# A change to a kernel

A Trainium2 kernel in raw Bass. Each change is traced through the code before it is run; then its result is given, and at the end why.

## The inputs

From the reference program:

~~~python
kernel_name = 'mk_vit_tower_cls_d2_tok_img512_r4_6244b1'
~~~

The reference program's inputs, by name, type and shape:

~~~text
x: float32 [32, 3, 64, 64]
cls_tok: float32 [1, 1, 128]
L0_tok_W: float32 [128, 768]
L0_tok_b: float32 [128]
L0_attn_wq: complex64 [8, 16, 16]
L0_attn_wk: complex64 [8, 16, 16]
L0_attn_wv: complex64 [8, 16, 16]
L0_attn_w1: complex64 [128, 128]
L0_attn_w2: complex64 [128, 128]
L0_attn_gn_scale: float32 [128]
L0_attn_gn_bias: float32 [128]
L0_ffn_gate_w: float32 [8, 128]
L0_ffn_gate_b: float32 [8]
L0_ffn_sw1: float32 [2, 512, 128]
L0_ffn_sb1: float32 [2, 512]
L0_ffn_sw2: float32 [2, 128, 512]
L0_ffn_sb2: float32 [2, 128]
L0_ffn_rw1: float32 [8, 512, 128]
L0_ffn_rb1: float32 [8, 512]
L0_ffn_rw2: float32 [8, 128, 512]
L0_ffn_rb2: float32 [8, 128]
L1_attn_w_qkv: float32 [128, 1536]
L1_attn_b_qkv: float32 [1536]
L1_attn_th1: float32 [8, 8]
L1_attn_th2: float32 [8, 8]
L1_attn_w_out: float32 [512, 128]
L1_attn_b_out: float32 [128]
L1_ffn_Wg: float32 [128, 32]
L1_ffn_W1: float32 [32, 128, 128]
L1_ffn_b1: float32 [32, 128]
L1_ffn_W2: float32 [32, 128, 128]
L1_ffn_b2: float32 [32, 128]
~~~

## The kernel

This version passes the check below. Parts that the changes do not touch are left out, as marked.

~~~python
from contextlib import ExitStack
import numpy as np
import concourse.bass as bass
from concourse import mybir
F32 = mybir.dt.float32
I32 = mybir.dt.int32
U32 = mybir.dt.uint32
F32R = mybir.dt.float32r
BF16 = mybir.dt.bfloat16
ALU = mybir.AluOpType
ACT = mybir.ActivationFunctionType
AX = mybir.AxisListType
B, S, D = 32, 17, 128
T = B * S
IMGS = 7
GT = IMGS * S
G = -(-T // GT)
KC = 6
H, E16 = 8, 16
EA, FF, FC = 10, 512, 4
NS = 2
ER = EA - NS
WR = 2 * ER + NS
DH = 64
HALF = T // 2
HC = 4
EM = 32
CAP = int(np.ceil(1.25 * 2 * T / EM))
SLOTS = CAP + CAP % 2
CHUNK = 8
QS = EM // CHUNK
CW = CHUNK * SLOTS
PAIR = 2 * SLOTS
FAR = 64
TURN_BANK = (5, 5, 5, 0)
RSQRT_SEED = 0x5F3759DF
V_BANKS = (4, 7, 3, 6)
EPS = 1e-5
def rows(g):
    return min(GT, T - g * GT)
def cols(g):
    return slice(g * GT, g * GT + rows(g))
def build(nc, dram, out):
    with ExitStack() as ctx:
        def sb(name, shape, dt=F32):
            return ctx.enter_context(nc.sbuf_tensor(name, shape, dt))
        def sb_in(scope, name, shape, dt=F32):
            return scope.enter_context(nc.sbuf_tensor(name, shape, dt))
        def sem(name):
            return ctx.enter_context(nc.semaphore(name))
        ps = ctx.enter_context(nc.psum_tensor("ps", [128, 8, 512], F32))
        ident = sb("ident", [128, 128])
# ... lines 53 to 73 left out
        before = sb("before", [GT, GT], BF16)
# ... lines 75 to 128 left out
        with ExitStack() as retention:
# ... lines 130 to 134 left out
            gn_scale = sb_in(retention, "gn_scale", [GT, D])
            gn_bias = sb_in(retention, "gn_bias", [GT, D])
            decay = sb_in(retention, "decay", [GT, 4, 2, GT])
            kT = sb_in(retention, "kT", [128, 2, T])
            qab = sb_in(retention, "qab", [128, 4, T])
            vg = sb_in(retention, "vg", [GT, G, 3 * D])
            sd = sb_in(retention, "sd", [GT, 2, 4, 2, 2, GT])
            y = sb_in(retention, "y", [GT, G, D])
            yc = sb_in(retention, "yc", [GT, G, D])
            gate = sb_in(retention, "gate", [GT, G, D])
            gate_s = sb_in(retention, "gate_s", [GT, G, D])
            gate_o = sb_in(retention, "gate_o", [GT, G, D])
            gn_sum = sb_in(retention, "gn_sum", [GT, G * H])
            gn_rstd = sb_in(retention, "gn_rstd", [GT, G * H])
            gn_tmp = sb_in(retention, "gn_tmp", [GT, G * H])
            zT = sb_in(retention, "zT", [128, T])
            sign = sb_in(retention, "sign", [128, 1])
            embed_ind = sb_in(retention, "embed_ind", [2, GT])
            embed_rows = sb_in(retention, "embed_rows", [2, D])
        with ExitStack() as hidden0:
            hid = sb_in(hidden0, "hid", [128, 2, FC, T])
            hid_hi = sb_in(hidden0, "hid_hi", [128, 2, FC, T], F32R)
            hid_lo = sb_in(hidden0, "hid_lo", [128, 2, FC, T], F32R)
            xT_hi = sb_in(hidden0, "xT_hi", [128, T], F32R)
            xT_lo = sb_in(hidden0, "xT_lo", [128, T], F32R)
# ... lines 160 to 189 left out
        rstd_ready = sem("rstd_ready")
        stats_ready = sem("stats_ready")
        aggr_ready = sem("aggr_ready")
        xn_turned = sem("xn_turned")
        xT_ready = sem("xT_ready")
        proj_done = sem("proj_done")
        proj_out = sem("proj_out")
        vg_done = sem("vg_done")
        vg_out = sem("vg_out")
        s_done = sem("s_done")
        s_out = sem("s_out")
        y_done = sem("y_done")
        y_out = sem("y_out")
        gexp_ready = sem("gexp_ready")
        gexp1_ready = sem("gexp1_ready")
        grecip_ready = sem("grecip_ready")
        pool_step = sem("pool_step")
        gates_ready = sem("gates_ready")
        z_ready = sem("z_ready")
        z_turned = sem("z_turned")
        zT_ready = sem("zT_ready")
        ret_done = sem("ret_done")
        logits_done = sem("logits_done")
        shifted = sem("shifted")
        exp_ready = sem("exp_ready")
# ... lines 215 to 281 left out
        def here(eng, *names):
            for n in names:
                eng.wait_ge(loaded[n], 16)
        def halves(ap):
            return ap.rearrange("p (a n) -> p a n", a=2)
        @blk.sync
        def _(sp):
            def load(name, dst, src):
                sp.dma_start(dst, src).then_inc(loaded[name], 16)
            load("patch_w", patch_w[:], dram["patch_w"])
            for c in range(KC):
# ... lines 293 to 339 left out
        def _(pool):
            def load(name, dst, src):
                pool.dma_start(dst, src).then_inc(loaded[name], 16)
            nc.gpsimd.memset(h[:, G - 1, :], 0.0)
            nc.gpsimd.memset(vg[:, G - 1, :], 0.0)
# ... lines 345 to 350 left out
            nc.gpsimd.memset(minus_half[:], -0.5)
            nc.gpsimd.memset(w_rows[:].bitcast(F32), 1.0).then_inc(zeroed, 1)
            load("embed_rows", embed_rows[:], dram["embed_rows"])
            load("embed_ind", embed_ind[:], dram["embed_ind"])
# ... lines 355 to 357 left out
            def rstd(nth):
                for g in range(G):
                    pool.wait_ge(var_ready, nth * G + g + 1)
                    nc.gpsimd.tensor_tensor(ln_rstd[:, g:g + 1], ln_var[:, g:g + 1], minus_half[:],
                                            ALU.pow).then_inc(rstd_ready, 1)
            pool.wait_ge(zeroed, 1)
            rstd(0)
            load("pair_sel", pair_sel[:], dram["pair_sel"])
            load("before", before[:], dram["before"])
            load("ones", ones[:], dram["ones"])
            pool.wait_ge(gexp_ready, 1)
            nc.gpsimd.tensor_scalar(gate[:], gate[:], 1.0, None, ALU.add).then_inc(gexp1_ready, 1)
            pool.wait_ge(grecip_ready, 1)
            nc.gpsimd.tensor_tensor(gate[:], gate[:], vg[:, :, 2 * D:3 * D], ALU.mult).then_inc(pool_step, 1)
            pool.wait_ge(pool_step, 1)
            here(pool, "gn_scale", "gn_bias")
            nc.gpsimd.tensor_tensor(gate_s[:], gate[:], gn_scale[:].unsqueeze(1).to_broadcast([GT, G, D]),
                                    ALU.mult).then_inc(gates_ready, 1)
            nc.gpsimd.tensor_tensor(gate_o[:], gate[:], gn_bias[:].unsqueeze(1).to_broadcast([GT, G, D]),
                                    ALU.mult).then_inc(gates_ready, 1)
            def split_w1(e, slot, w_use, reuse):
                pool.wait_ge(w1_loaded[slot], w_use)
                if reuse:
                    pool.wait_ge(up_done, e * FC - FC)
                nc.gpsimd.tensor_tensor(w1_hi[slot][:], w1_slot[slot][:], one[:].to_broadcast([128, FF]),
                                        ALU.mult).then_inc(w1_hi_ready, 1)
                pool.wait_ge(w1_hi_ready, e + 1)
                nc.gpsimd.tensor_tensor(w1_lo[slot][:], w1_slot[slot][:], w1_hi[slot][:].bitcast(F32),
                                        ALU.subtract).then_inc(w1_split, 1)
            def split_w2(e, slot, w_use, spent):
                pool.wait_ge(w2_loaded[slot], w_use)
                if spent is not None:
                    pool.wait_ge(down_done, spent)
                nc.gpsimd.tensor_tensor(w2_hi[slot][:], w2_slot[slot][:],
                                        one[:].unsqueeze(2).to_broadcast([128, FC, D]), ALU.mult).then_inc(w2_hi_ready, 1)
                pool.wait_ge(w2_hi_ready, e + 1)
                nc.gpsimd.tensor_tensor(w2_lo[slot][:], w2_slot[slot][:], w2_hi[slot][:].bitcast(F32),
                                        ALU.subtract).then_inc(w2_split, 1)
            for e in range(2):
                split_w1(e, e, 16, False)
                split_w2(e, e, 16, None)
            here(pool, "own_sel")
            nc.gpsimd.tensor_copy(pick_row[:], own_sel[:].unsqueeze(2).to_broadcast([WR, ER, 128])
                                  ).then_inc(pick_ready, 1)
            here(pool, "th1", "th2", "sel_m")
            nc.gpsimd.tensor_tensor(mix_w[:].rearrange("p h g m -> p (h g) m"),
                                    th1[:].unsqueeze(2).to_broadcast([GT, H * H, S]),
                                    sel_m[:].unsqueeze(1).to_broadcast([GT, H * H, S]),
                                    ALU.mult).then_inc(mixw_ready, 1)
            nc.gpsimd.tensor_tensor(mix2_w[:].rearrange("p c h m -> p (c h) m"),
                                    th2[:].rearrange("p c h -> p (c h)").unsqueeze(2).to_broadcast([HC * S, 2 * H, S]),
                                    sel_m[0:HC * S].unsqueeze(1).to_broadcast([HC * S, 2 * H, S]),
                                    ALU.mult).then_inc(mixw_ready, 1)
            rstd(1)
            for p in range(2):
                pool.wait_ge(hid_hi_ready, p + 1)
                nc.gpsimd.tensor_tensor(hid_lo[:, 0, 2 * p:2 * p + 2, :], hid[:, 0, 2 * p:2 * p + 2, :],
                                        hid_hi[:, 0, 2 * p:2 * p + 2, :].bitcast(F32),
                                        ALU.subtract).then_inc(hid_lo0_ready, 1)
            split_w1(2, 0, 32, True)
            split_w1(3, 1, 32, True)
            split_w2(2, 0, 32, 2)
            with pool.Fori(0, (EA - 4) // 2) as k:
                split_w1(k * 2 + 4, 0, k * 16 + 48, True)
                split_w2(k * 2 + 3, 1, k * 16 + 32, k * 4 + 6)
                split_w1(k * 2 + 5, 1, k * 16 + 48, True)
# ... lines 424 to 426 left out
            rstd(3)
            pool.wait_ge(xn_ready, 4 * G)
            nc.gpsimd.memset(buf[:, :, CW:], 0.0)
            nc.gpsimd.memset(mhid[:], 0.0).then_inc(gaps_zero, 1)
            pool.wait_ge(x_split, 1)
            nc.gpsimd.tensor_tensor(x_lo[:], xn[:], x_hi[:].bitcast(F32), ALU.subtract).then_inc(x_split, 1)
        @blk.scalar
        def _(act):
            def turn_out(layer):
                for g in range(G):
                    act.wait_ge(xn_turned, layer * G + g + 1)
                    nc.scalar.copy(xT[:, cols(g)], ps[:, TURN_BANK[layer] + g % 3, 0:rows(g)]).then_inc(xT_ready, 1)
            turn_out(0)
            here(act, "sign")
            for u in range(6):
# ... lines 442 to 444 left out
                if kind == 0:
                    nc.scalar.copy(halves(kT[:, j, :]), src).then_inc(proj_out, 1)
                elif kind == 1:
                    nc.scalar.activation(halves(qab[:, 2 * j, :]), src, ACT.Copy,
                                         scale=sign[:, 0:1]).then_inc(proj_out, 1)
                else:
                    nc.scalar.mul(halves(qab[:, 2 * j + 1, :]), src, -1.0).then_inc(proj_out, 1)
            act.wait_ge(zeroed, 1)
            for g in range(G):
                act.wait_ge(vg_done, g + 1)
                nc.scalar.copy(vg[0:rows(g), g, :], ps[0:rows(g), 4 + g % 4, 0:3 * D]).then_inc(vg_out, 1)
            act.wait_ge(vg_out, G)
            nc.scalar.activation(gate[:], vg[:, :, 2 * D:3 * D], ACT.Exp, scale=-1.0).then_inc(gexp_ready, 1)
            for g in range(G):
                act.wait_ge(y_done, g + 1)
                own = ps[0:rows(g), 4 + 2 * (g % 2):6 + 2 * (g % 2), :].rearrange("p b c -> p (b c)")
                for hh in range(H):
                    last = nc.scalar.copy(y[0:rows(g), g, hh * E16:(hh + 1) * E16],
                                          own[:, hh * (D + E16):hh * (D + E16) + E16])
                last.then_inc(y_out, 1)
            for g in range(G):
                act.wait_ge(z_turned, g + 1)
                nc.scalar.copy(zT[:, cols(g)], ps[:, 5 + g % 2, 0:rows(g)]).then_inc(zT_ready, 1)
            turn_out(1)
            act.wait_ge(shifted, 1)
            nc.scalar.activation(probs[:, :, 0:ER], probs[:, :, 0:ER], ACT.Exp).then_inc(exp_ready, 1)
            def gelus(e, parity, split=None, spent=None):
                for c in range(FC):
                    act.wait_ge(up_done, e * FC + (c + 1))
                    if split is not None and c % 2 == 0:
                        act.wait_ge(split[0], split[1] + c // 2)
                    nc.scalar.activation(halves(hid[:, parity, c]), ps[:, 2 * (c % 2):2 * (c % 2) + 2, 0:HALF],
# ... lines 477 to 485 left out
            for g in range(G):
                act.wait_ge(w_turned, g + 1)
                nc.scalar.copy(w_rowsT[:, cols(g)], ps[0:WR, 4 + g % 4, 0:rows(g)]).then_inc(wT_ready, 1)
            gelus(1, 1)
            gelus(2, 0, (hid_lo0_ready, 1), 2)
# ... lines 491 to 526 left out
            turn_out(3)
            nc.scalar.copy(x_hi[:], xn[:]).then_inc(x_split, 1)
            act.wait_ge(shifted, 2)
            nc.scalar.activation(probs[:], probs[:], ACT.Exp).then_inc(exp_ready, 1)
            for g in range(G):
                act.wait_ge(w_turned, G + g + 1)
                nc.scalar.copy(slotT[:, cols(g)], ps[0:EM, 3 + g % 4, 0:rows(g)]).then_inc(wT_ready, 1)
            def gathered(q):
                act.wait_ge(gather_done, q + 1)
                nc.scalar.copy(buf[:, q % 2, 0:CW], ps[:, 0, 0:CW]).then_inc(buf_ready, 1)
            gathered(0)
            for g in range(G):
                act.wait_ge(w_turned, 2 * G + g + 1)
                nc.scalar.copy(weightT[0:EM, cols(g)], ps[0:EM, 3 + g % 4, 0:rows(g)]).then_inc(wT_ready, 1)
            here(act, "moe_b1")
            for q in range(QS):
# ... lines 543 to 553 left out
                act.wait_ge(mdown_done, q + 1)
                nc.scalar.copy(o_hi[:, q], ps[0:PAIR, 3, :]).then_inc(mout_hi, 1)
            act.wait_ge(combined, QS)
            nc.scalar.copy(halves(yT[:]), ps[:, 6:8, 0:HALF]).then_inc(yT_ready, 1)
        @blk.vector
        def _(dve):
            steps = [0]
            def step(ins):
                steps[0] += 1
                ins.then_inc(dve_step, 1)
                dve.wait_ge(dve_step, steps[0])
            def rsqrt(out_, var, tmp):
                step(nc.vector.tensor_scalar(out_.bitcast(I32), var.bitcast(I32), -0.5, float(RSQRT_SEED),
                                             ALU.mult, ALU.add))
                for _ in range(3):
                    step(nc.vector.tensor_tensor(tmp, out_, out_, ALU.mult))
                    step(nc.vector.scalar_tensor_tensor(tmp, tmp, -0.5, var, ALU.mult, ALU.mult))
                    step(nc.vector.scalar_tensor_tensor(out_, tmp, 1.5, out_, ALU.add, ALU.mult))
            def stats(nth, g):
                dve.wait_ge(h_joined, nth * G + g + 1)
                nc.vector.bn_stats(bn[:, g, :], h[:, g, :]).then_inc(stats_ready, 1)
            def aggregate(nth, g):
                dve.wait_ge(stats_ready, nth * G + g + 1)
                nc.vector.bn_aggr(mv[:, g, :], bn[:, g, :]).then_inc(aggr_ready, 1)
            def variance(nth, g):
                dve.wait_ge(aggr_ready, nth * G + g + 1)
                nc.vector.tensor_scalar(ln_var[:, g:g + 1], mv[:, g, 1:2], EPS, None,
                                        ALU.add).then_inc(var_ready, 1)
            def normalise(nth, g):
                dve.wait_ge(rstd_ready, nth * G + g + 1)
                nc.vector.tensor_scalar(xn[:, g, :], h[:, g, :], mv[:, g, 0:1], ln_rstd[:, g:g + 1],
                                        ALU.subtract, ALU.mult).then_inc(xn_ready, 1)
            def layernorm(nth, join):
                for t in range(G + 4):
                    if t < G:
                        join(t).then_inc(h_joined, 1)
                    for late, piece in ((1, stats), (2, aggregate), (3, variance), (4, normalise)):
                        if 0 <= t - late < G:
                            piece(nth, t - late)
            def top2(n_experts, nth):
# ... lines 594 to 596 left out
                nc.vector.tensor_tensor(p, p, r_max[:].unsqueeze(2).to_broadcast(shape),
                                        ALU.subtract).then_inc(shifted, 1)
                dve.wait_ge(exp_ready, nth)
                step(nc.vector.tensor_reduce(r_sum[:], p, AX.X, ALU.add))
# ... lines 601 to 615 left out
                                              second[:, :, 0:n_experts], ALU.add)
                if nth == 2:
                    ins.then_inc(picked_ready, 1)
                    dve.wait_ge(picked_ready, 1)
                else:
                    step(ins)
            dve.wait_ge(zeroed, 1)
            def embedded(g):
                dve.wait_ge(embed_done, g + 1)
                return nc.vector.tensor_copy(h[0:rows(g), g, :], ps[0:rows(g), g, 0:D])
            layernorm(0, embedded)
            here(dve, "decay")
            for g in range(G):
                n = rows(g)
                if g >= 2:
                    dve.wait_ge(y_done, g - 1)
                for r in range(4):
                    u = 4 * g + r
                    dve.wait_ge(s_done, u + 1)
                    src = ps[0:n, u % 4, 0:4 * GT].rearrange("p (j a n) -> p j a n", j=2, a=2)[:, :, :, 0:n]
                    nc.vector.tensor_tensor(sd[0:n, g % 2, r, :, :, 0:n], src,
                                            decay[0:n, r, :, 0:n].unsqueeze(2).to_broadcast([n, 2, 2, n]),
                                            ALU.mult).then_inc(s_out, 1)
                if g == 1:
                    dve.wait_ge(gexp1_ready, 1)
                    nc.vector.reciprocal(gate[:], gate[:]).then_inc(grecip_ready, 1)
            per_head = [GT, G * H, E16]
            y_h = y[:].rearrange("p g (h e) -> p (g h) e", h=H)
            yc_h = yc[:].rearrange("p g (h e) -> p (g h) e", h=H)
            dve.wait_ge(y_out, G)
            step(nc.vector.tensor_reduce(gn_sum[:], y_h, AX.X, ALU.add))
            step(nc.vector.tensor_scalar(gn_sum[:], gn_sum[:], 1.0 / E16, None, ALU.mult))
            step(nc.vector.tensor_tensor(yc_h, y_h, gn_sum[:].unsqueeze(2).to_broadcast(per_head), ALU.subtract))
            step(nc.vector.tensor_tensor(y[:], yc[:], yc[:], ALU.mult))
            step(nc.vector.tensor_reduce(gn_sum[:], y_h, AX.X, ALU.add))
            step(nc.vector.tensor_scalar(gn_sum[:], gn_sum[:], 1.0 / E16, EPS, ALU.mult, ALU.add))
            rsqrt(gn_rstd[:], gn_sum[:], gn_tmp[:])
            step(nc.vector.tensor_tensor(yc_h, yc_h, gn_rstd[:].unsqueeze(2).to_broadcast(per_head), ALU.mult))
            dve.wait_ge(gates_ready, 2)
            step(nc.vector.tensor_tensor(yc[:], yc[:], gate_s[:], ALU.mult))
            nc.vector.tensor_tensor(yc[:], yc[:], gate_o[:], ALU.add).then_inc(z_ready, 1)
            def retained(g):
                n = rows(g)
                dve.wait_ge(ret_done, g + 1)
                return nc.vector.tensor_tensor(h[0:n, g, :], ps[0:n, g, 0:D], h[0:n, g, :], ALU.add)
            layernorm(1, retained)
            for g in range(G):
                dve.wait_ge(xT_ready, G + g + 1)
                step(nc.vector.tensor_copy(xT_hi[:, cols(g)], xT[:, cols(g)]))
                nc.vector.tensor_tensor(xT_lo[:, cols(g)], xT[:, cols(g)], xT_hi[:, cols(g)].bitcast(F32),
                                        ALU.subtract).then_inc(xT_split, 1)
            n = rows(G - 1)
            here(dve, "gate_b", "iota")
# ... lines 669 to 677 left out
            nc.vector.tensor_tensor(w_rows[:, :, ER:2 * ER], weight[:, :, 0:ER],
                                    w_rows[:, :, 0:ER].bitcast(F32), ALU.subtract).then_inc(weight_ready, 1)
            def low(e, parity, p):
                dve.wait_ge(hid_hi_ready, e * 2 + (p + 1))
                nc.vector.tensor_tensor(hid_lo[:, parity, 2 * p:2 * p + 2, :], hid[:, parity, 2 * p:2 * p + 2, :],
                                        hid_hi[:, parity, 2 * p:2 * p + 2, :].bitcast(F32),
                                        ALU.subtract).then_inc(hid_lo_ready, 1)
            def spread_weights(first, last_):
                for x in range(first, last_):
                    dve.wait_ge(w_all_done, x + 1)
                    nc.vector.tensor_copy(halves(w_all[:, x, :]), ps[:, 6:8, 0:HALF]).then_inc(w_all_out, 1)
            def combine0(e, parity):
                for a in range(2):
                    half = slice(a * HALF, (a + 1) * HALF)
                    dve.wait_ge(down_done, e * 2 + (3 + a))
                    nc.vector.tensor_tensor(scaled[:, half], ps[:, 6 - 2 * parity + a, 0:HALF],
                                            w_all[:, bass.ds(e - NS, 1), half].rearrange("p a n -> p (a n)"),
                                            ALU.mult).then_inc(scaled_ready, 1)
                    dve.wait_ge(scaled_ready, e * 2 + (a - 3))
                    nc.vector.tensor_tensor(acc[:, half], acc[:, half], scaled[:, half],
                                            ALU.add).then_inc(down_used, 1)
            spread_weights(0, 2)
            low(1, 1, 0)
# ... lines 701 to 724 left out
            def experts_joined(g):
                n = rows(g)
                dve.wait_ge(acc_turned, g + 1)
                return nc.vector.tensor_tensor(h[0:n, g, :], ps[0:n, g, 0:D], h[0:n, g, :],
                                               ALU.add)
# ... lines 730 to 733 left out
            def values_out(g):
                n = rows(g)
                dve.wait_ge(v_done, g + 1)
                nc.vector.tensor_tensor(v1[0:n, g, :], ps[0:n, V_BANKS[g % 4], :], b_v[0:n, :],
                                        ALU.add).then_inc(v_out, 1)
            def mask_dots(g):
                n = rows(g)
                if g >= 2:
                    dve.wait_ge(mix_done, g - 1)
                for p in range(2):
                    dve.wait_ge(dots_done, 2 * g + p + 1)
                    src = ps[0:n, p, 0:4 * GT].rearrange("p (c n) -> p c n", c=4)[:, :, 0:n]
                    nc.vector.tensor_tensor(dots_m[0:n, g % 2, p, :, 0:n], src,
                                            block_scaled[0:n, 0:n].unsqueeze(1).to_broadcast([n, 4, n]),
                                            ALU.mult).then_inc(dots_out, 1)
# ... lines 749 to 753 left out
            for i in range(G + 3):
# ... lines 755 to 757 left out
                if i < G:
# ... lines 759 to 762 left out
                    nc.vector.tensor_tensor(sm_e[0:n, i % 2], mixed,
                                            sm_max[0:n, i % 2].unsqueeze(2).to_broadcast([n, H, S]),
                                            ALU.subtract).then_inc(mix_read, 1)
                if i < G:
                    dve.wait_ge(sme_ready, i + 1)
# ... lines 768 to 829 left out
            def onehots(q, g):
                if q >= QS:
                    return
                m = rows(g)
                if q >= 2:
                    dve.wait_ge(wrow_done, q - 1)
                nc.vector.tensor_tensor(
                    disp[0:m, q % 2, g].rearrange("p (e c) -> p e c", e=CHUNK),
                    slots[0:m, g, q * CHUNK:(q + 1) * CHUNK].unsqueeze(2).to_broadcast([m, CHUNK, SLOTS]),
                    slot_row[0:m].unsqueeze(1).to_broadcast([m, CHUNK, SLOTS]),
                    ALU.is_equal).then_inc(onehot_ready, 1)
# ... lines 841 to 846 left out
            nc.vector.tensor_tensor(w_hl[:, :, CHUNK:2 * CHUNK], w_q, w_hl[:, :, 0:CHUNK].bitcast(F32),
                                    ALU.subtract).then_inc(w_split, 1)
            def slot_weights(q):
                dve.wait_ge(wrow_done, q + 1)
                if q >= 2:
                    dve.wait_ge(wcast_done, q - 1)
                nc.vector.tensor_tensor(
                    wrow[:, q % 2].rearrange("p (e c) -> p e c", e=CHUNK),
                    ps[0:2 * CHUNK, 2, 0:CW].rearrange("p (e c) -> p e c", e=CHUNK),
                    own_row[:].unsqueeze(2).to_broadcast([2 * CHUNK, CHUNK, SLOTS]),
                    ALU.mult).then_inc(wrow_ready, 1)
            def backs(q, units):
                for u in range(8 * q + units[0], 8 * q + units[1]):
                    dve.wait_ge(spread_done, u + 1)
                    if q >= 2:
                        dve.wait_ge(combined, q - 1)
                    nc.vector.tensor_scalar(halves(back[:, (u // 2) % 8, :])[:, u % 2],
                                            ps[0:PAIR, 4 + u % 2, 0:HALF],
                                            slot_col[:, 0:1], None, ALU.is_equal).then_inc(back_ready, 1)
            def low_out(q):
                dve.wait_ge(mout_hi, q + 1)
                nc.vector.tensor_tensor(o_lo[:, q], ps[0:PAIR, 3, :], o_hi[:, q].bitcast(F32),
                                        ALU.subtract).then_inc(mout_lo, 1)
            dve.wait_ge(gaps_zero, 1)
            onehots(1, 0)
# ... lines 872 to 910 left out
            for g in range(G):
                n = rows(g)
                dve.wait_ge(y_turned, g + 1)
                nc.vector.scalar_tensor_tensor(ymoe[0:n, g, :], ps[0:n, g, 0:D], kept[0:n, g:g + 1],
                                               h[0:n, g, :], ALU.mult, ALU.add).then_inc(result_ready, 1)
        @blk.tensor
        def _(pe):
            def mm(out_, lhsT, rhs, first=True, last=True):
                return nc.tensor.matmul(out_, lhsT, rhs, start=first, stop=last)
            def turn(ready, base, src, turned, evacuated, after=False, bank=5, banks=2, groups=range(G), between=None):
                for g in groups:
                    n = rows(g)
                    pe.wait_ge(ready, base[g])
                    if g >= banks or after:
                        pe.wait_ge(evacuated[0], evacuated[1] + max(g + 1 - banks, 0))
                    nc.tensor.transpose(ps[0:src.shape[2], bank + g % banks, 0:n], src[0:n, g, :],
                                        ident[0:n, 0:n]).then_inc(turned, 1)
                    if between is not None and g >= 1:
                        between(g - 1)
            def turn_tokens(layer, groups=range(G), between=None):
                turn(xn_ready, [layer * G + g + 1 for g in range(G)], xn, xn_turned, (xT_ready, layer * G),
                     bank=TURN_BANK[layer], banks=3, groups=groups, between=between)
# ... lines 933 to 939 left out
            for g in range(G):
                n = rows(g)
                mm(ps[0:n, g, 0:D], patchesT[:, KC - 1, cols(g)], patch_w[:, KC - 1, :], False, False)
                mm(ps[0:n, g, 0:D], embed_ind[:, 0:n], embed_rows[:], False, True).then_inc(embed_done, 1)
            here(pe, "ident")
            turn_tokens(0)
# ... lines 946 to 957 left out
            def scores(g):
                n = rows(g)
                for r in range(4):
                    u = 4 * g + r
                    if u >= 4:
                        pe.wait_ge(s_out, u - 3)
                    dst = ps[0:n, u % 4, 0:4 * GT].rearrange("p (j a n) -> p j a n", j=2, a=2)
                    for j in range(2):
                        last = mm(dst[:, j, :, 0:n], kT[32 * r:32 * r + 32, j, cols(g)],
                                  qab[32 * r:32 * r + 32, 2 * j:2 * j + 2, cols(g)])
                    last.then_inc(s_done, 1)
            def retain(g):
                n = rows(g)
                pe.wait_ge(s_out, 4 * g + 4)
                if g >= 2:
                    pe.wait_ge(y_out, g - 1)
                for hh in range(H):
                    r, j = hh % 4, hh // 4
                    dst = ps[0:n, 4 + 2 * (g % 2) + j, r * D:(r + 1) * D]
                    mm(dst, sd[0:n, g % 2, r, j, 0, 0:n], vg[0:n, g, 0:D], True, False)
                    last = mm(dst, sd[0:n, g % 2, r, j, 1, 0:n], vg[0:n, g, D:2 * D], False, True)
                last.then_inc(y_done, 1)
            pe.wait_ge(proj_out, 6)
            scores(0)
            pe.wait_ge(vg_out, G)
            for g in range(1, G):
                scores(g)
                retain(g - 1)
            retain(G - 1)
            turn(z_ready, [1] * G, yc, z_turned, (zT_ready, 0))
            here(pe, "w_ret_out")
            for g in range(G):
                n = rows(g)
                pe.wait_ge(zT_ready, g + 1)
                mm(ps[0:n, g, 0:D], zT[:, cols(g)], w_ret_out[:]).then_inc(ret_done, 1)
            def logits(layer, g, bank, w):
                n_e = w.shape[1]
                pe.wait_ge(xT_ready, layer * G + g + 1)
                mm(ps[0:rows(g), bank, g * n_e:(g + 1) * n_e], xT[:, cols(g)], w[:]).then_inc(logits_done, 1)
            here(pe, "gate_w")
            turn_tokens(1, between=lambda g: logits(1, g, 4, gate_w))
            logits(1, G - 1, 4, gate_w)
            def up(e, slot, peeled_first=False, after_chunk=None):
                pe.wait_ge(w1_split, e + 1)
                for c in range(FC):
# ... lines 1003 to 1010 left out
                    if after_chunk is not None:
                        after_chunk(c)
            def down(e, slot, pair, used=None, first=True, final=True, first_expert=False, after_half=None):
                pe.wait_ge(w2_split, e + 1)
                for a in range(2):
# ... lines 1016 to 1030 left out
            def all_weights(x):
                if x >= 1:
                    pe.wait_ge(w_all_out, x)
                for a in range(2):
                    last = mm(ps[:, 6 + a, 0:HALF], pick_row[:, x, :], w_rowsT[:, a * HALF:(a + 1) * HALF])
                last.then_inc(w_all_done, 1)
# ... lines 1037 to 1046 left out
            for a in range(2):
                mm(ps[:, 4 + a, 0:HALF], b2_rows[:], w_rowsT[:, a * HALF:(a + 1) * HALF].bitcast(F32),
                   False, True).then_inc(down_done, 1)
            up(3, 1)
            pe.wait_ge(w_all_out, ER)
# ... lines 1052 to 1058 left out
            for g in range(G):
                pe.wait_ge(down_used, 2 * (EA - 1) - (1 if (g + 1) * GT <= HALF else 0))
                nc.tensor.transpose(ps[0:rows(g), g, 0:D], acc[:, cols(g)],
                                    ident[:]).then_inc(acc_turned, 1)
            turn_tokens(2)
            here(pe, "w_qkv", "w_out")
# ... lines 1065 to 1072 left out
            def values(g):
                if g >= len(V_BANKS):
                    pe.wait_ge(v_out, g - len(V_BANKS) + 1)
                mm(ps[0:rows(g), V_BANKS[g % 4], :], xT[:, cols(g)], w_qkv[:, 2 * H * DH:]).then_inc(v_done, 1)
            pe.wait_ge(qk_out, 8)
            pe.wait_ge(mixw_ready, 2)
            def dots(g):
                n = rows(g)
                if g >= 1:
                    pe.wait_ge(dots_out, 2 * g)
                for c in range(4):
                    for p in range(2):
                        last = mm(ps[0:n, p, c * GT:c * GT + n], k1T[64 * p:64 * p + 64, c, cols(g)],
                                  qT[64 * p:64 * p + 64, c, cols(g)])
                        if c == 3:
                            last.then_inc(dots_done, 1)
            def mix(g):
                n = rows(g)
                pe.wait_ge(dots_out, 2 * g + 2)
                if g >= 1:
                    pe.wait_ge(mix_read, g)
                for hh in range(H):
                    last = mm(ps[0:n, 2, 0:H * S], dots_m[0:n, g % 2, hh % 2, hh // 2, 0:n],
                              mix_w[0:n, hh].rearrange("p g m -> p (g m)"), hh == 0, hh == H - 1)
                last.then_inc(mix_done, 1)
            def turn_probs(g):
                n = rows(g)
                pe.wait_ge(smp_ready, g + 1)
                if g >= 1:
                    pe.wait_ge(attn_ready, 2 * g)
                flat = sm_p[0:n, g % 2].rearrange("p h m -> p (h m)")
                for c in range(2):
                    last = nc.tensor.transpose(ps[0:HC * S, 5, c * 128:c * 128 + n],
                                               flat[:, c * HC * S:(c + 1) * HC * S], ident[0:n, 0:n])
                last.then_inc(p_turned, 1)
            def mix2(g):
                n = rows(g)
                pe.wait_ge(pT_ready, g + 1)
                for c in range(2):
                    last = mm(ps[0:n, 5, 0:H * S], pT[:, g % 2, c, 0:n],
                              mix2_w[:, c].rearrange("p h m -> p (h m)"), c == 0, c == 1)
                last.then_inc(mix2_done, 1)
            def turn_attn(g):
                n = rows(g)
                for p in range(2):
                    pe.wait_ge(attn_ready, 2 * g + p + 1)
                    if g >= 1:
                        pe.wait_ge(attnT_ready, 2 * g + p - 1)
                    elif p == 0:
                        pe.wait_ge(v_out, G)
                    for i in range(4):
                        last = nc.tensor.transpose(ps[0:n, 4 + 3 * p, i * GT:i * GT + n],
                                                   attn[0:n, g % 2, 4 * p + i, 0:n], ident[0:n, 0:n])
                    last.then_inc(attn_turned, 1)
            def attend(g):
                n = rows(g)
                pe.wait_ge(attnT_ready, 2 * g + 2)
                if g >= 1:
                    pe.wait_ge(ao_ready, g)
                for hh in range(H):
                    last = mm(ps[64 * (hh % 2):64 * (hh % 2) + 64, 3, (hh // 2) * GT:(hh // 2) * GT + n],
                              v1[0:n, g, hh * DH:(hh + 1) * DH], attnT[0:n, g % 2, hh // 4, hh % 4, 0:n])
                last.then_inc(pv_done, 1)
            def project(g):
                n = rows(g)
                pe.wait_ge(ao_ready, g + 1)
                if g >= 1:
                    pe.wait_ge(h_joined, 3 * G + g)
                for c in range(4):
                    last = mm(ps[0:n, 6, 0:D], aoT[:, g % 2, c, 0:n], w_out[:, c, :], c == 0, c == 3)
                last.then_inc(proj1_done, 1)
# ... lines 1144 to 1197 left out
            def weight_rows(q):
                if q >= 1:
                    pe.wait_ge(mhid_ready, q)
                for g in range(G):
                    n = rows(g)
                    last = mm(ps[0:2 * CHUNK, 2, 0:CW], w_hl[0:n, g * QS + q, :], disp[0:n, q % 2, g, :],
                              g == 0, g == G - 1)
                last.then_inc(wrow_done, 1)
            def moe_up(q, part):
                if part == 0:
                    pe.wait_ge(buf_ready, q + 1)
                    pe.wait_ge(gaps_zero, 1)
                    if q >= 1:
                        pe.wait_ge(relu_ready, 2 * q)
                for e in range(4 * part, 4 * part + 4):
                    last = mm(ps[:, 1, e * SLOTS:(e + 3) * SLOTS], m1[:, q * CHUNK + e, :],
                              buf[:, q % 2, e * SLOTS:(e + 3) * SLOTS])
                if part == 1:
                    last.then_inc(mup_done, 1)
            def weight_cast(q):
                pe.wait_ge(wrow_ready, q + 1)
                mm(ps[:, 2, 0:CW], ones_r[:], wrow[:, q % 2, :]).then_inc(wcast_done, 1)
            def moe_down(q, part):
                if part == 0:
                    pe.wait_ge(mhid_ready, q + 1)
                    if q >= 1:
                        pe.wait_ge(mout_lo, q)
                for p in (2 * part, 2 * part + 1):
                    for half in range(2):
                        last = mm(ps[0:PAIR, 3, p * D:(p + 1) * D],
                                  mhid[:, q, p, half * SLOTS:half * SLOTS + PAIR],
                                  m2[:, q * CHUNK + 2 * p + half, :], half == 0, half == 1)
                if part == 1:
                    last.then_inc(mdown_done, 1)
            def spread(u):
                if u >= 2:
                    pe.wait_ge(back_ready, u - 1)
                mm(ps[0:PAIR, 4 + u % 2, 0:HALF], pair_sel[:, u // 2, :],
                   slotT[:, (u % 2) * HALF:(u % 2 + 1) * HALF]).then_inc(spread_done, 1)
            def combine(q, part):
                if part == 0:
                    pe.wait_ge(mout_lo, q + 1)
                    pe.wait_ge(back_ready, 8 * q + 8)
                for p in (2 * part, 2 * part + 1):
                    for o in (o_hi, o_lo):
                        for a in range(2):
                            last = mm(ps[:, 6 + a, 0:HALF], o[:, q, p * D:(p + 1) * D],
                                      back[:, (4 * q + p) % 8, a * HALF:(a + 1) * HALF], False,
                                      q == QS - 1 and p == 3 and o is o_lo)
                if part == 1:
                    last.then_inc(combined, 1)
# ... lines 1249 to 1288 left out
def lay_out(i):
# ... lines 1290 to 1300 left out
    def parts(w):
        return w.view(f).reshape(*w.shape, 2)
# ... lines 1303 to 1305 left out
    for hh in range(H):
# ... lines 1307 to 1319 left out
    at = np.arange(GT)
# ... lines 1321 to 1349 left out
    a["slot_col"] = np.tile(c, 2)[:, None]
    a["pair_sel"] = (np.arange(EM)[:, None, None] == 2 * np.arange(EM // 2)[:, None] +
                     np.arange(PAIR) // SLOTS).astype(f)
    a["own_row"] = np.tile(np.eye(CHUNK, dtype=f), (2, 1))
# ... lines 1354 to 1358 left out
def kernel(**inputs):
    import concourse.bacc as bacc
    from concourse.bass_utils import run_bass_kernel_spmd
    arrays = lay_out({k: np.ascontiguousarray(v) for k, v in inputs.items()})
    nc = bacc.Bacc("TRN2", target_bir_lowering=False, num_devices=1)
    dram = {k: nc.dram_tensor("in_" + k, v.shape, mybir.dt.from_np(v.dtype), kind="ExternalInput").ap()
            for k, v in arrays.items()}
    out = nc.dram_tensor("out_h", (T, D), F32, kind="ExternalOutput").ap()
    build(nc, dram, out)
    r = run_bass_kernel_spmd(nc, [{"in_" + k: v for k, v in arrays.items()}], core_ids=[0])
    return r.results[0]["out_h"].reshape(B, S, D)
~~~

## The check

Each version is built for the chip and then run in the instruction-level simulator with its race detector on. The run must end, and the outputs must be finite and agree with the reference within bounds. A version can fail by a data race, a semaphore race, a deadlock, NaN or inf, wrong values, a read of memory that it has not written, or a refusal by the build. The simulator fills memory that was never written with NaN and refuses most reads of bytes that still belong to an earlier tile.

## Change 1, to the kernel above

~~~diff
--- before.py
+++ after.py
@@ -144,7 +144,10 @@
             gate = sb_in(retention, "gate", [GT, G, D])
             gate_s = sb_in(retention, "gate_s", [GT, G, D])
             gate_o = sb_in(retention, "gate_o", [GT, G, D])
-            gn_sum = sb_in(retention, "gn_sum", [GT, G * H])
+            yT_raw = sb_in(retention, "yT_raw", [128, 2, 2, GT])
+            gn_bn = sb_in(retention, "gn_bn", [GT, G * H, 6])
+            gn_mv = sb_in(retention, "gn_mv", [GT, G * H, 2])
+            gn_var = sb_in(retention, "gn_var", [GT, G * H])
             gn_rstd = sb_in(retention, "gn_rstd", [GT, G * H])
             gn_tmp = sb_in(retention, "gn_tmp", [GT, G * H])
             zT = sb_in(retention, "zT", [128, T])
@@ -199,6 +202,12 @@
         s_done = sem("s_done")
         s_out = sem("s_out")
         y_done = sem("y_done")
+        yT_out = sem("yT_out")
+        yh_turned = sem("yh_turned")
+        gn_mean_ready = sem("gn_mean_ready")
+        centred = sem("centred")
+        gn_step = sem("gn_step")
+        gated = sem("gated")
         y_out = sem("y_out")
         gexp_ready = sem("gexp_ready")
         gexp1_ready = sem("gexp1_ready")
@@ -367,7 +376,7 @@
             load("ones", ones[:], dram["ones"])
             pool.wait_ge(gexp_ready, 1)
             nc.gpsimd.tensor_scalar(gate[:], gate[:], 1.0, None, ALU.add).then_inc(gexp1_ready, 1)
-            pool.wait_ge(grecip_ready, 1)
+            pool.wait_ge(grecip_ready, G)
             nc.gpsimd.tensor_tensor(gate[:], gate[:], vg[:, :, 2 * D:3 * D], ALU.mult).then_inc(pool_step, 1)
             pool.wait_ge(pool_step, 1)
             here(pool, "gn_scale", "gn_bias")
@@ -408,6 +417,11 @@
                                     th2[:].rearrange("p c h -> p (c h)").unsqueeze(2).to_broadcast([HC * S, 2 * H, S]),
                                     sel_m[0:HC * S].unsqueeze(1).to_broadcast([HC * S, 2 * H, S]),
                                     ALU.mult).then_inc(mixw_ready, 1)
+            pool.wait_ge(gn_mean_ready, 1)
+            nc.gpsimd.tensor_tensor(yc[:].rearrange("p g (h e) -> p (g h) e", h=H),
+                                    y[:].rearrange("p g (h e) -> p (g h) e", h=H),
+                                    gn_mv[:, :, 0:1].to_broadcast([GT, G * H, E16]),
+                                    ALU.subtract).then_inc(centred, 1)
             rstd(1)
             for p in range(2):
                 pool.wait_ge(hid_hi_ready, p + 1)
@@ -455,13 +469,19 @@
                 nc.scalar.copy(vg[0:rows(g), g, :], ps[0:rows(g), 4 + g % 4, 0:3 * D]).then_inc(vg_out, 1)
             act.wait_ge(vg_out, G)
             nc.scalar.activation(gate[:], vg[:, :, 2 * D:3 * D], ACT.Exp, scale=-1.0).then_inc(gexp_ready, 1)
-            for g in range(G):
-                act.wait_ge(y_done, g + 1)
-                own = ps[0:rows(g), 4 + 2 * (g % 2):6 + 2 * (g % 2), :].rearrange("p b c -> p (b c)")
-                for hh in range(H):
-                    last = nc.scalar.copy(y[0:rows(g), g, hh * E16:(hh + 1) * E16],
-                                          own[:, hh * (D + E16):hh * (D + E16) + E16])
-                last.then_inc(y_out, 1)
+            for g in range(G + 1):
+                if g < G:
+                    act.wait_ge(y_done, g + 1)
+                    nc.scalar.copy(yT_raw[:, g % 2, :, 0:rows(g)],
+                                   ps[:, 4 + g % 2, 0:2 * GT].rearrange("p (j n) -> p j n", j=2)[:, :, 0:rows(g)]
+                                   ).then_inc(yT_out, 1)
+                if g >= 1:
+                    f, n = g - 1, rows(g - 1)
+                    act.wait_ge(yh_turned, f + 1)
+                    nc.scalar.copy(
+                        y[0:n, f, :].rearrange("p (j r e) -> p j r e", j=2, r=4),
+                        ps[0:n, 6 + f % 2, 0:256].rearrange("p (j r e) -> p j r e", j=2, r=4)[:, :, :, 0:E16]
+                    ).then_inc(y_out, 1)
             for g in range(G):
                 act.wait_ge(z_turned, g + 1)
                 nc.scalar.copy(zT[:, cols(g)], ps[:, 5 + g % 2, 0:rows(g)]).then_inc(zT_ready, 1)
@@ -625,6 +645,10 @@
                 return nc.vector.tensor_copy(h[0:rows(g), g, :], ps[0:rows(g), g, 0:D])
             layernorm(0, embedded)
             here(dve, "decay")
+            def head_stats(g):
+                dve.wait_ge(y_out, g + 1)
+                for hh in range(H):
+                    nc.vector.bn_stats(gn_bn[:, g * H + hh, :], y[:, g, hh * E16:(hh + 1) * E16]).then_inc(gn_step, 1)
             for g in range(G):
                 n = rows(g)
                 if g >= 2:
@@ -636,24 +660,35 @@
                     nc.vector.tensor_tensor(sd[0:n, g % 2, r, :, :, 0:n], src,
                                             decay[0:n, r, :, 0:n].unsqueeze(2).to_broadcast([n, 2, 2, n]),
                                             ALU.mult).then_inc(s_out, 1)
-                if g == 1:
+                for f in ((), (0,), (1, 2), (3, 4), ())[g]:
                     dve.wait_ge(gexp1_ready, 1)
-                    nc.vector.reciprocal(gate[:], gate[:]).then_inc(grecip_ready, 1)
-            per_head = [GT, G * H, E16]
-            y_h = y[:].rearrange("p g (h e) -> p (g h) e", h=H)
-            yc_h = yc[:].rearrange("p g (h e) -> p (g h) e", h=H)
-            dve.wait_ge(y_out, G)
-            step(nc.vector.tensor_reduce(gn_sum[:], y_h, AX.X, ALU.add))
-            step(nc.vector.tensor_scalar(gn_sum[:], gn_sum[:], 1.0 / E16, None, ALU.mult))
-            step(nc.vector.tensor_tensor(yc_h, y_h, gn_sum[:].unsqueeze(2).to_broadcast(per_head), ALU.subtract))
-            step(nc.vector.tensor_tensor(y[:], yc[:], yc[:], ALU.mult))
-            step(nc.vector.tensor_reduce(gn_sum[:], y_h, AX.X, ALU.add))
-            step(nc.vector.tensor_scalar(gn_sum[:], gn_sum[:], 1.0 / E16, EPS, ALU.mult, ALU.add))
-            rsqrt(gn_rstd[:], gn_sum[:], gn_tmp[:])
-            step(nc.vector.tensor_tensor(yc_h, yc_h, gn_rstd[:].unsqueeze(2).to_broadcast(per_head), ALU.mult))
+                    nc.vector.reciprocal(gate[:, f, :], gate[:, f, :]).then_inc(grecip_ready, 1)
+                if g >= 3:
+                    head_stats(g - 3)
+            for g in range(G - 3, G):
+                head_stats(g)
+                for hh in range(H * (g - (G - 3)), H * (g - (G - 3)) + H):
+                    dve.wait_ge(gn_step, H * (G - 3))
+                    nc.vector.bn_aggr(gn_mv[:, hh, :], gn_bn[:, hh, :])
+            dve.wait_ge(gn_step, H * G)
+            for hh in range(3 * H, G * H):
+                last = nc.vector.bn_aggr(gn_mv[:, hh, :], gn_bn[:, hh, :])
+            last.then_inc(gn_mean_ready, 1)
+            dve.wait_ge(gn_mean_ready, 1)
+            step(nc.vector.tensor_scalar(gn_var[:], gn_mv[:, :, 1], EPS, None, ALU.add))
+            rsqrt(gn_rstd[:], gn_var[:], gn_tmp[:])
             dve.wait_ge(gates_ready, 2)
-            step(nc.vector.tensor_tensor(yc[:], yc[:], gate_s[:], ALU.mult))
-            nc.vector.tensor_tensor(yc[:], yc[:], gate_o[:], ALU.add).then_inc(z_ready, 1)
+            step(nc.vector.tensor_tensor(gate_s[:].rearrange("p g (h e) -> p (g h) e", h=H),
+                                         gate_s[:].rearrange("p g (h e) -> p (g h) e", h=H),
+                                         gn_rstd[:].unsqueeze(2).to_broadcast([GT, G * H, E16]), ALU.mult))
+            dve.wait_ge(centred, 1)
+            for g in range(G + 1):
+                if g < G:
+                    nc.vector.tensor_tensor(yc[:, g, :], yc[:, g, :], gate_s[:, g, :], ALU.mult).then_inc(gated, 1)
+                if g >= 1:
+                    dve.wait_ge(gated, g)
+                    nc.vector.tensor_tensor(yc[:, g - 1, :], yc[:, g - 1, :], gate_o[:, g - 1, :],
+                                            ALU.add).then_inc(z_ready, 1)
             def retained(g):
                 n = rows(g)
                 dve.wait_ge(ret_done, g + 1)
@@ -970,21 +1005,35 @@
                 n = rows(g)
                 pe.wait_ge(s_out, 4 * g + 4)
                 if g >= 2:
+                    pe.wait_ge(yT_out, g - 1)
+                for j in range(2):
+                    for a in range(2):
+                        for r in range(4):
+                            at = a * D + (4 * j + r) * E16
+                            last = mm(ps[32 * r:32 * r + 32, 4 + g % 2, j * GT:j * GT + n],
+                                      vg[0:n, g, at:at + 32], sd[0:n, g % 2, r, j, a, 0:n], a == 0, a == 1)
+                last.then_inc(y_done, 1)
+            def turn_heads(g):
+                n = rows(g)
+                pe.wait_ge(yT_out, g + 1)
+                if g >= 2:
                     pe.wait_ge(y_out, g - 1)
-                for hh in range(H):
-                    r, j = hh % 4, hh // 4
-                    dst = ps[0:n, 4 + 2 * (g % 2) + j, r * D:(r + 1) * D]
-                    mm(dst, sd[0:n, g % 2, r, j, 0, 0:n], vg[0:n, g, 0:D], True, False)
-                    last = mm(dst, sd[0:n, g % 2, r, j, 1, 0:n], vg[0:n, g, D:2 * D], False, True)
-                last.then_inc(y_done, 1)
+                for j in range(2):
+                    last = nc.tensor.transpose(ps[0:n, 6 + g % 2, j * D:(j + 1) * D], yT_raw[:, g % 2, j, 0:n],
+                                               ident[:])
+                last.then_inc(yh_turned, 1)
             pe.wait_ge(proj_out, 6)
             scores(0)
             pe.wait_ge(vg_out, G)
             for g in range(1, G):
                 scores(g)
                 retain(g - 1)
+                if g >= 2:
+                    turn_heads(g - 2)
             retain(G - 1)
-            turn(z_ready, [1] * G, yc, z_turned, (zT_ready, 0))
+            turn_heads(G - 2)
+            turn_heads(G - 1)
+            turn(z_ready, [g + 1 for g in range(G)], yc, z_turned, (zT_ready, 0))
             here(pe, "w_ret_out")
             for g in range(G):
                 n = rows(g)
~~~

### Trace

1. Hunks in order.
- Retention buffers: `gn_sum` goes; `yT_raw` [128,2,2,119], `gn_bn` [119,40,6], `gn_mv` [119,40,2] and `gn_var` [119,40] come.
- Six new semaphores: `yT_out`, `yh_turned`, `gn_mean_ready`, `centred`, `gn_step`, `gated`.
- Pool: waits `grecip_ready` for G; gains a subtract of `y` and `gn_mv` into `yc` before `rstd(1)`.
- Scalar: `y` now comes in two stages, banks 4/5 to `yT_raw`, then banks 6/7 to `y`.
- Vector: `head_stats`, reciprocals split per group, 40 `bn_aggr`, `rsqrt` on `gn_var`, gating of `gate_s`, and a pipelined `z_ready` per group.
- Tensor: `retain` produces transposed heads; `turn_heads` turns them back; `turn(z_ready, ...)` takes per-group counts.

2. Constants. T = 544, GT = 119, G = 5, rows are 119 four times and then 68. H = 8, E16 = 16, so there are 40 head columns.

3. Do the `retain` operands give the same numbers? The old output column for head hh was bank j, column r*128 + 16*hh, values `vg` columns 16*hh. The new `at = a * D + (4 * j + r) * E16` starts at the same head, with 16 extra columns; the last is at 240, ending at 272 of 384. `lhsT` is [n,32], `rhs` is `sd` [n,n], so the output is [32,n] at partitions 32r. Key is contracted and query is free, as wanted. The 16 surplus rows are dropped by `[:, :, :, 0:E16]`. Closed.

4. Do the accumulation groups disturb each other in bank 4+g%2? In quadrant r the order is j0 a0 (start), j0 a1, j1 a0 (start), j1 a1. The Trainium skill's PSUM page says the first matmul of a group clears bits over bank and quadrant, never data. The j0 group is complete when j1 clears, and other r are other quadrants. Start partitions 0/32/64/96 are legal column tiles. Columns end at 238 of 512.

5. Is the turn back laid out correctly? `yT_raw[:, g % 2, j, 0:n]` is [128,n], output [n,128] at j*128 in bank 6+g%2. The copy reads 256 columns as (j r e) with e = 32, keeps 16, and writes `y` as (j r e), head 4j+r. Correct. All 128 partitions of `yT_raw` are written, because four r blocks cover them.

6. Slot reuse for `yT_raw` and its banks. At g = 2 scalar overwrites slot 0; its previous trip waited `yh_turned` 1, meaning `turn_heads(0)` read it. At g = 4 the previous trip waited 3, covering group 2. PE `retain(2)` waits `yT_out` 1, `retain(4)` waits 3. `turn_heads(2)` waits `y_out` 1, `turn_heads(4)` waits 3. Banks 4 to 7 were freed by `pe.wait_ge(vg_out, G)`. These hold.

7. Can the rings of waits lock? PE at g=3 runs scores(3), `retain(2)`, `turn_heads(1)`; vector at g=3 finishes `s_out` 16 then waits `y_out` 1, which needs `turn_heads(0)`, already placed before scores(3). At g=4 vector waits `y_out` 2, needing `turn_heads(1)`, before scores(4). Scalar's trip 4 waits `y_done` 5; `retain(4)` needs `s_out` 20 and `yT_out` 3, both earlier. The last waits, `yh_turned` 4 and 5, come after. Pool reaches the `gn_mean_ready` wait after loads and gates that nothing of the new vector tail blocks. No cycle.

8. Reciprocals: the tuple yields 0 at g=1, 1,2 at g=2, 3,4 at g=3, so five increments meet `grecip_ready` G. Each is behind `gexp1_ready` 1.

9. Does `y[:, 4, :]` beyond row 68 hold data? The old reduction read all 119 partitions of `y`, and old writers wrote `rows(g)` only; the filler is in lines left out beside the `vg` memset. The new full-height `bn_stats` asks for no more bytes than the old reduction did.

10. Head statistics, by hand. Each `bn_stats` increments `gn_step`: groups 0 and 1 in the score loop bring it to 16. Then:
- g=2: `head_stats(2)` makes increments 17..24; aggregates 0..7 need 8, the wait is `H * (G - 3)` = 16. Covered.
- g=3: increments 25..32; aggregates 8..15 need 16, wait 16. Covered exactly.
- g=4: increments 33..40; aggregates 16..23 read `gn_bn` of group 2, which need 17..24. The wait is still 16.
The wait does not depend on g, so head 16 needs 17 and head 23 needs 24, while 16 is all that is demanded.

11. Does something else order those reads? Between them vector waits `y_out` 4 and 5. Those come from scalar, behind `yh_turned` and `yT_out`; none of that chain waits on `gn_step`. The `dve.wait_ge(gn_step, H * G)` comes only afterwards. Sixteen `bn_stats` lie between writer and reader, and the Trainium skill's VectorE page measured that one intervening op removes the stale read, so values are probably right. But the same page says the pipeline flush does not make a same-engine read after write safe, and that the compiler wants a semaphore. The formal order is absent.

12. Remaining aggregates: 24..39 follow the wait for 40, and only the last increments `gn_mean_ready`; vector is strict FIFO, and the same last-increment form carries the group. `gn_var` reads after that wait; pool reads `gn_mv` after it too.

13. Gating: `gate_s` is scaled after `gates_ready` 2 under `step`; `centred` 1 guards `yc`; add g-1 waits `gated` g. `z_ready` g+1 matches the turn of group g. Banks 5 and 6 are free because `z_ready` follows all five `y_out`. (y-mean)*gate_s*rstd+gate_o equals the old product reordered; `bn_aggr` column 1 is the variance, EPS added once.

14. Operands: pool touches only SBUF. Growth is about 3 KiB in a scope that another overlays; the total cannot be formed.

15. Weighing. Layout, accumulation, ring waits and values all hold. The one open point is certain on every schedule: `bn_aggr` for heads 16..23 reads `gn_bn` bytes whose writers are ordered by no wait. The race detector is expected to report it, before any value differs. The doubt is whether it counts vector order with many instructions between as enough.

Verdict before the run: it fails with a data race (chance of passing: 23 in 100).

### Result

The version failed with a data race.

~~~text
RaceCondition: Single-core race (core 0)
READ(gn_bn) without proper synchronization with prior op WRITE(gn_bn) which is DVE instruction #67, but this READ is only synchronized with DVE instructions through #66.
Prior Instruction I-866 : DVE BNStats wait:S[y_out]>=3 out=[dt.float32@gn_bn_set+96:[[240, 119], [1, 6]]] in=[dt.float32@y_set+256:[[640, 119], [1, 16]]]  update:S[gn_step]++1
Current Instruction I-925 : DVE BNStatsAggregate wait:S[gn_step]>=16 out=[dt.float32@gn_mv_set+32:[[80, 119], [1, 2]]] in=[dt.float32@gn_bn_set+96:[[240, 119], [1, 6]]] 
~~~

## Trying a fix

Step 10 found it: offset 96 at six values per head is head 16, so prior I-866 makes increment 17, while I-925 waits for 16. The demand must grow with `g`; `H * g` gives 16, 24, 32, against needs of 8, 16, 24.

~~~diff
--- before.py
+++ after.py
@@ -669,5 +669,5 @@
                 head_stats(g)
                 for hh in range(H * (g - (G - 3)), H * (g - (G - 3)) + H):
-                    dve.wait_ge(gn_step, H * (G - 3))
+                    dve.wait_ge(gn_step, H * g)
                     nc.vector.bn_aggr(gn_mv[:, hh, :], gn_bn[:, hh, :])
             dve.wait_ge(gn_step, H * G)
~~~

At g = 4 the wait is 32, past the 24 that heads 16 to 23 need. Every count demanded has already been issued by `head_stats`, so the new waits cannot lock, and the later wait for 40 covers the other heads. What remains is a fault hidden until now: the moved overlay of the retention buffers, or the Pool subtract behind loads in left-out lines. Passing is likely. Chance of passing: 84 in 100.

The patched version passed the check.

The patch cures the fault: the check passes, and each read of `gn_bn` now stands behind a wait that counts its writer; the patched version was not run on a chip. It demands one group more than each trip reads, where `H * (g - 1)` would be exact, so each trip's aggregates also wait for a group that they do not read. Nothing of the change is undone. The run showed neither of the hidden faults that the forecast named; its remark on left-out lines was a guess.

## Why change 1 failed

The rule that decides the case comes from the message: a Vector read must stand behind a wait that takes in its writer, directly or through a later instruction, or behind an explicit drain, even on the same engine. Before the change the statistics ran under `step`, which makes Vector wait for each instruction's own increment of `dve_step`; the split chain lost that protection.

On a chip harm is unlikely (not run). Between I-866 and I-925 stand 39 other Vector compute instructions, and the Trainium skill's VectorE page measured that one intervening op removes the stale read. It measured other ops, though, and also says the drain does not make a same-engine read after write safe.

The trace in hindsight. The forecast was right, by the right cause. Step 10 decided it. Step 11 is false for head 16, the reported pair: "Sixteen `bn_stats` lie between writer and reader". There are 23 (7 left of group 2, 8 of group 3, 8 of group 4) plus 16 `bn_aggr`; sixteen holds only for head 23. Step 9 rested on left-out lines for the rows of `y` beyond 68. The failure itself settles that the checker does not accept Vector issue order alone over that distance. The patched version keeps the single increment on the last `bn_aggr`, so the form that step 12 relied on is accepted by the check.

To carry over. When a statistics chain is split per group and interleaved on the Vector engine, recompute for each trip the semaphore count its reads need; a wait value that does not grow with the loop index fails on the first trip whose reads need more than it and are covered by no other wait or explicit drain, here the last.
